# A change to a kernel

A Trainium2 kernel in Tile. Each change is traced through the code before it is run; then its result is given, and at the end why.

## The inputs

From the reference program:

~~~python
kernel_name = 'mk_sandwich_d1_jaxref_r4_e464f4'
def setup_inputs(seed: int=0):
    np.random.seed(seed)
    _w = jnp.asarray
    def _L0_attn_setup():
        import jax, jax.numpy as jnp
        import numpy as np
        EPS = 1e-06
        N_HEADS = 16
        def _stable_softmax(x):
            x_max = jax.lax.stop_gradient(jnp.max(x, axis=-1, keepdims=True))
            exp_x = jnp.exp(jnp.clip(x - x_max, -50.0, 50.0))
            return exp_x / (jnp.sum(exp_x, axis=-1, keepdims=True) + EPS)
        key = jax.random.key(seed)
        k1, k2, k3 = jax.random.split(key, 3)
        B, S, D = (2, 512, 256)
        x = jax.random.normal(k1, (B, S, D), dtype=jnp.float32)
        Wqkv = jax.random.normal(k2, (3 * D, D), dtype=jnp.float32) * 0.02
        Wout = jax.random.normal(k3, (D, D), dtype=jnp.float32) * (0.02 / np.sqrt(2))
        return {'x': x, 'Wqkv': Wqkv, 'Wout': Wout}
    _L0_attn_in = _L0_attn_setup()
    def _L0_ffn_setup():
        import jax, jax.numpy as jnp
        import numpy as np
        D_IN, D_HID = (256, 1024)
        def _ternary(key, shape):
            return jax.random.randint(key, shape, -1, 2).astype(jnp.float32)
        def _tlin(x, w, s):
            return jnp.einsum('bsi,oi->bso', x, w) * s
        key = jax.random.key(seed)
        ks = jax.random.split(key, 12)
        inv = lambda fan: 1.0 / np.sqrt(fan).astype(np.float32)
        return {'x': jax.random.normal(ks[0], (4, 512, D_IN), dtype=jnp.float32), 'w1_w': _ternary(ks[1], (D_HID, D_IN)), 'w1_s': jax.random.uniform(ks[2], (D_HID,), dtype=jnp.float32) * inv(D_IN), 'w2_w': _ternary(ks[3], (D_HID, D_IN)), 'w2_s': jax.random.uniform(ks[4], (D_HID,), dtype=jnp.float32) * inv(D_IN), 'h1_w': _ternary(ks[5], (D_HID, D_HID)), 'h1_s': jax.random.uniform(ks[6], (D_HID,), dtype=jnp.float32) * inv(D_HID), 'h2_w': _ternary(ks[7], (D_HID, D_HID)), 'h2_s': jax.random.uniform(ks[8], (D_HID,), dtype=jnp.float32) * inv(D_HID), 'w3_w': _ternary(ks[9], (D_IN, D_HID)), 'w3_s': jax.random.uniform(ks[10], (D_IN,), dtype=jnp.float32) * inv(D_HID)}
    _L0_ffn_in = _L0_ffn_setup()
    _d = {'L0_attn_x': _L0_attn_in['x'], 'L0_attn_Wqkv': _L0_attn_in['Wqkv'], 'L0_attn_Wout': _L0_attn_in['Wout'], 'L0_ffn_w1_w': _L0_ffn_in['w1_w'], 'L0_ffn_w1_s': _L0_ffn_in['w1_s'], 'L0_ffn_w2_w': _L0_ffn_in['w2_w'], 'L0_ffn_w2_s': _L0_ffn_in['w2_s'], 'L0_ffn_h1_w': _L0_ffn_in['h1_w'], 'L0_ffn_h1_s': _L0_ffn_in['h1_s'], 'L0_ffn_h2_w': _L0_ffn_in['h2_w'], 'L0_ffn_h2_s': _L0_ffn_in['h2_s'], 'L0_ffn_w3_w': _L0_ffn_in['w3_w'], 'L0_ffn_w3_s': _L0_ffn_in['w3_s']}
    _x0 = _d['L0_attn_x']
    _d['L0_attn_x'] = jax.random.normal(jax.random.fold_in(jax.random.key(seed), 1), (4, 1024, 256), dtype=_x0.dtype)
    del _x0
    return _d
~~~

## The kernel

This version passes the check below. Parts that the changes do not touch are left out, as marked.

~~~python
import math
from collections import deque
from contextlib import ExitStack
import concourse.bass as bass
import concourse.tile as tile
from concourse import mybir
from concourse.masks import make_identity
from concourse._compat import with_exitstack
F32 = mybir.dt.float32
F32R = mybir.dt.float32r
BF16 = mybir.dt.bfloat16
I32 = mybir.dt.int32
# ... lines 13 to 17 left out
HEADS = 16
DH = 16
SLOT = 32
HPG = P // SLOT
NG = HEADS // HPG
PARTS = 4
ROWS = PARTS * DH
RING = 8
TURN = 3
# ... lines 27 to 34 left out
NQ = 512
WIDE = 1024
TPQ = NQ // P
SLOTS = 4
@with_exitstack
def tile_attention_ffn_block(ctx: ExitStack, tc: tile.TileContext, x, wqk, wv, wo, w1, w1s, w2, w2s, h1, h1s, h2, h2s, w3, w3s, out):
    nc = tc.nc
    B, S, D = x.shape
    bad = ctx.enter_context(tc.tile_pool(name="flag", bufs=1)).tile([1, 1], I32, name="bad")
    tile_fast(tc, x, wqk, wv, wo, w1, w1s, w2, w2s, h1, h1s, h2, h2s, w3, w3s, out, bad)
    failed = nc.values_load(bad[0:1, 0:1], min_val=0, max_val=1 << 24)
# ... lines 46 to 54 stand in the diff
        self.minus_half = const.tile([P, TPQ], F32, name="minus_half")
        nc.vector.memset(self.minus_half, -0.5)
    def gather(self, tiles, i0=0, mv=None):
        nc = self.nc
        if mv is None:
            mv = self.small.tile([P, TPQ, 2], F32, tag="mv", name="mv", bufs=self.bufs)
        for i, t in enumerate(tiles):
            st = self.small.tile([P, 6], F32, tag="st", name="st", bufs=self.bufs)
# ... lines 63 to 72 left out
    def stats(self, tiles):
        return self.root(self.gather(tiles), len(tiles))
# ... lines 75 to 86 left out
def tile_fast(ctx: ExitStack, tc: tile.TileContext, x, wqk, wv, wo, w1, w1s, w2, w2s, h1, h1s, h2, h2s, w3, w3s, out, bad):
    nc = tc.nc
    B, S, D = x.shape
    HID = w1.shape[1]
    DC = D // P
    HC = HID // P
    NT = S // P
    NH = S // NQ
    HPT = P // DH
    GPT = HPT // HPG
    const = ctx.enter_context(tc.tile_pool(name="const", bufs=1))
    xpool = ctx.enter_context(tc.tile_pool(name="x", bufs=1))
    small = ctx.enter_context(tc.tile_pool(name="small", bufs=3))
    dram = ctx.enter_context(tc.tile_pool(name="rounded", bufs=1, space=bass.MemoryType.DRAM))
    shuffle = ctx.enter_context(tc.tile_pool(name="shuffle", bufs=2, space=bass.MemoryType.DRAM))
    xs = [xpool.tile([P, NT, D], F32, tag=f"x{b}", name=f"x{b}") for b in range(B)]
    assert EARLY == NH * P
    def pieces(h, view):
        t, n = NH + (TPQ - 1) * h, TPQ * h
        return (slice(n, n + 1), view[:, h : h + 1, :]), (slice(n + 1, n + TPQ), view[:, t : t + TPQ - 1, :])
    def load_x(b, halves=range(NH)):
        view = x[b].rearrange("(t p) d -> p t d", p=P)
        for h in halves:
            for at, tokens in pieces(h, view):
                nc.sync.dma_start(out=xs[b][:, at, :], in_=tokens)
# ... lines 112 to 124 left out
    counts = sum(w.shape[0] * w.shape[1] for w in weights.values()) // (P * WIDE)
# ... lines 126 to 133 left out
    ps = ctx.enter_context(tc.tile_pool(name="ps", bufs=3, space=PSUM))
    ps_acc = ctx.enter_context(tc.tile_pool(name="ps_acc", bufs=1, space=PSUM))
    ps_misc = ctx.enter_context(tc.tile_pool(name="ps_misc", bufs=1, space=PSUM))
    with ExitStack() as actx, ExitStack() as rctx:
        aw = actx.enter_context(tc.tile_pool(name="aw", bufs=1, side="right"))
# ... lines 139 to 154 left out
        def load_rest():
# ... lines 156 to 159 left out
            rest = [load_half(2, h) for h in range(NH)]
# ... lines 161 to 167 left out
        cq = {(w, m, k): keep.tile([P, S], F32R, name=f"c{'qk'[w]}{m}{k}") for w in range(2) for m in range(DC) for k in ("hi", "lo")}
        cv = aw.tile([P, NT, D], F32, name="cv")
        stacks = {(w, i, u): keep.tile([P, S], F32R, name=f"s{'qk'[w]}{i}{u}") for w in range(2) for i in range(2) for u in range(2)}
        vaug = []
# ... lines 172 to 176 left out
        on = [aw.tile([P, DC, NQ // SLOT, SLOT], F32, name=f"on{h}") for h in range(NH)]
# ... lines 178 to 182 left out
        work = actx.enter_context(tc.tile_pool(name="work", bufs=2, side="right"))
        def misc(name):
            return ps_misc.tile([P, NQ], F32, tag="misc", name=name)
        def round_weights(n, c):
# ... lines 187 to 196 left out
            return [Step(load, 2, False), Step(cast, 4, False)]
        made_factors = [0]
        def round_corners(n, c, x):
            st = {}
            half = NQ // 2
# ... lines 202 to 206 left out
            def store(r, k0, k1):
                nc.gpsimd.dma_start(
                    out=factors[n][k0:k1, :, c, x * half : (x + 1) * half].rearrange("k p n -> p k n").bitcast(F32),
                    in_=r.bitcast(F32).rearrange("p (k n) -> p k n", n=half)[:, : k1 - k0],
                )
            def plain():
                r = work.tile([P, WIDE], F32R, tag="wr", name="wr", bufs=1)
                nc.gpsimd.tensor_copy(r[:, 0:half], st["w"][:, 0:half])
                nc.gpsimd.tensor_copy(r[:, half : 3 * half], st["w"][:, 2 * half : 4 * half])
                store(r, 0, 3)
            def sums():
                r = work.tile([P, WIDE], F32R, tag="wr", name="wr", bufs=1)
                s1, s2, s3, s4 = (r[:, k * half : (k + 1) * half] for k in range(4))
                a11, a21, a12, a22 = (st["w"][:, k * half : (k + 1) * half] for k in range(4))
# ... lines 221 to 226 left out
            return [Step(load, 2, False), Step(plain, 3, False), Step(sums, 1, False)]
        def by_slots(o, w, i, **flags):
            for j in range(0, P, SLOT):
                nc.tensor.matmul(o[j : j + SLOT, :], w[:, j : j + SLOT], i, **flags)
# ... lines 231 to 234 left out
        def prologue(b, space, copy):
# ... lines 236 to 239 left out
                def run():
                    st["mv", h] = norms.gather(rows(h)[i : i + 2], i, st.get(("mv", h)))
                return run
            def root(h):
                def run():
                    st["ln", h] = norms.root(st["mv", h])
                return run
            def apply(h, i0):
                def run():
                    if i0 == 0:
                        st["xn"] = work.tile([P, TPQ, D], F32, tag="xn", name="xn", bufs=1)
                    for i in range(i0, i0 + 2):
                        norms.apply(st["xn"][:, i, :], rows(h)[i], st["ln", h], i)
                return run
            def transposes(h, c):
                def run():
                    if h == c == 0:
                        st["xT"] = work.tile([P, DC, S], F32, tag="xT", name=f"xT_{b}", bufs=1)
                    pt = space(f"pt_{b}_{h}_{c}")
                    for i in range(TPQ):
                        nc.tensor.transpose(pt[:, i * P : (i + 1) * P], st["xn"][:, i, c * P : (c + 1) * P], ident)
# ... lines 261 to 279 stand in the diff
                    nc.vector.scalar_tensor_tensor(lo, pp, scale, hi.bitcast(F32), ALU.mult, ALU.subtract)
                return run
            def squares(w, m, h):
                def run():
                    sq = st["sq", w, m] = work.tile([P, NQ], BF16, tag="sq", name="sq", bufs=2)
                    hi = cq[w, m, "hi"][:, h * NQ : (h + 1) * NQ].bitcast(F32)
                    nc.vector.tensor_mul(sq, hi, hi)
                return run
            def total(m):
                def run():
                    if m == 0:
                        st["norm"] = work.tile([P, NT], F32, tag="norm", name=f"norm_{b}", bufs=2)
                        st["sum"] = work.tile([P, DC], F32, tag="sum", name="sum", bufs=2)
                        st["sum2"] = work.tile([P, DC], BF16, tag="sum2", name="sum2", bufs=2)
                    t = st["sum"][:, m : m + 1]
                    nc.vector.tensor_reduce(t, cq[1, m, "hi"].bitcast(F32), AX.X, ALU.add)
                    nc.gpsimd.tensor_tensor(st["sum2"][:, m : m + 1], t, t, ALU.mult)
                return run
            def bound(m, h):
                def run():
                    pn = space(f"pn_{b}_{m}_{h}")
                    for w in range(2):
                        nc.tensor.matmul(pn[SLOT * (2 * m + w) : SLOT * (2 * m + w + 1), :], heads_bf, st["sq", w, m], start=True, stop=True)
                    own = slice(2 * SLOT * m, 2 * SLOT * (m + 1))
                    nc.vector.tensor_reduce(st["norm"][own, TPQ * h : TPQ * (h + 1)], pn[own, :].rearrange("p (t n) -> p t n", n=P), AX.X, ALU.max)
# ... lines 305 to 310 left out
            def flag():
                pr = space(f"pr_{b}")
                for i in range(2):
                    nc.tensor.matmul(pr[0:1, i * P : (i + 1) * P], st["kinds"][:, i : i + 1], ident, start=True, stop=True)
                for m in range(DC):
                    nc.tensor.matmul(pr[0:1, 2 * P + SLOT * m : 2 * P + SLOT * (m + 1)], st["sum2"][:, m : m + 1], heads_bf, start=True, stop=True)
# ... lines 317 to 322 left out
                    nc.vector.tensor_mul(bounds[:, i].rearrange("p (m n) -> p m n", m=DC), qs[:, i], top.rearrange("p (m n) -> p m n", m=DC))
                most = work.tile([1, 2], F32, tag="most", name="most", bufs=1)
                nc.vector.tensor_reduce(most, bounds, AX.X, ALU.max)
                k = counts + 2 * b
                for i, limit in enumerate((SAFE, math.log(S / FULL))):
                    limit = 0.98 * limit * limit * S * S / (1 + SPREAD)
# ... lines 329 to 336 stand in the diff
                for h in range(NH):
                    flags[m] += [Step(squares(w, m, h), 1, False, work=1) for w in range(2)] + [Step(bound(m, h), 1, work=1)]
            flags[-1] += [Step(gauge, 0, False, work=0.4), Step(flag, 1, work=2)]
            return norm, xt, qk, v, flags
        def copies(g, w, c0=0, c1=S):
            m, i = g // GPT, g % 2
            def copy(u, j, n):
                def run(queue):
                    k = "hi" if (j // 2 == 0 if w == 0 else j % 2 == 0) else "lo"
                    r = (g % GPT) * HPG * DH + (2 * u + n) * DH
                    o = n * ROWS + j * DH
                    queue.dma_start(out=stacks[w, i, u][o : o + DH, c0:c1].bitcast(F32), in_=cq[w, m, k][r : r + DH, c0:c1].bitcast(F32))
                return run
            return [copy(u, j, n) for u in range(2) for j in range(PARTS) for n in range(2)]
        def few(run_all, n):
            def some(part):
                return lambda: [run() for run in part]
            return [Step(some(run_all[i : i + n]), 1, False) for i in range(0, len(run_all), n)]
        def stack(b, g):
            outstanding.append((b, g))
            def done():
                stacked[g % 2] = b, g
                outstanding.remove((b, g))
            steps = few([lambda copy=copy: copy(nc.sync) for w in (1, 0) for copy in copies(g, w)], 4 if g < GPT or later["qk1"] == b else 6)
            steps[0].ready = lambda: g < GPT or later["qk1"] == b
            return steps + [Step(done, 0, False)]
        def slots(b, g, t0=0, t1=NT):
            def run():
                nc.gpsimd.tensor_copy(
                    vaug[g % 2][:, t0:t1, :, 0:DH], cv[:, t0:t1, HPG * DH * g : HPG * DH * (g + 1)].rearrange("p t (h e) -> p t h e", e=DH)
                )
                slotted[g % 2] = b, g, t1
            return run
        stacked, slotted, outstanding = [None] * 2, [None] * 2, []
        tiles = [(b, g, h, c, u) for b in range(B) for g in range(NG) for h in range(NH) for c in range(NT) for u in range(2)]
        def pair(k):
# ... lines 373 to 389 stand in the diff
                tops[b, g, h] = work.tile([P, 2, 2, P], F32, tag="top", name="top")
            if c:
                top = tops[b, g, h]
                nc.vector.tensor_max(top, top if c > 1 else pair(k - 2)[:, :, :, 0:P], pair(k)[:, :, :, 0:P])
        def quotients(g, h, em, o):
            o = o.rearrange("p (j s) -> p j s", s=SLOT)
            den = small.tile([P, NQ // SLOT], F32, tag="den", name="den")
            n = P // SLOT
# ... lines 398 to 401 left out
            nc.vector.tensor_mul(on[h][:, g // GPT, :, e : e + DH], o[:, :, 0:DH], den.unsqueeze(2).to_broadcast([P, NQ // SLOT, DH]))
        def divide(g, h, o, top):
            there = shuffle.tile([HPG, P, P], F32, tag="top", name="top_d")
            folded = work.tile([P, P // SLOT, P], F32, tag="folded", name="folded", bufs=1)
            nc.sync.dma_start(out=there.rearrange("i k q -> k i q"), in_=top.rearrange("p u n q -> p (u n) q"))
            def back():
                nc.sync.dma_start(out=folded, in_=there.rearrange("i (k s) q -> (i k) s q", s=P // SLOT))
# ... lines 409 to 412 left out
            def run():
                em = small.tile([P, P // SLOT], F32, tag="em", name="em")
                nc.vector.tensor_reduce(em, folded[:, 1].rearrange("p (j k) -> p j k", k=SLOT), AX.X, ALU.max)
                quotients(g, h, em, o)
            return [Step(back, 2, False), Step(fold, 2, False, work=1.2), Step(run, 1, False, work=1.4)]
        def divide_last(g, h, o, top):
            def run():
                turned = work.tile([P, P // SLOT, P], F32, tag="folded", name="turned", bufs=1)
                flat, n = top.rearrange("p u n q -> p (u n q)"), HPG * P // SLOT
                nc.vector.transpose(turned.rearrange("p s q -> p (s q)"), flat)
                nc.vector.tensor_reduce(flat[:, 0:n], turned.rearrange("p s (j k) -> p (s j) k", k=SLOT), AX.X, ALU.max)
                parts = flat[0:SLOT, n : n + n * P // SLOT].rearrange("p (k n) -> p k n", n=n)
                for k in range(P // SLOT):
                    nc.vector.tensor_copy(parts[:, k], flat[SLOT * k : SLOT * (k + 1), 0:n])
                most = flat[0:SLOT, P : P + n]
                nc.vector.tensor_reduce(most, parts.rearrange("p k n -> p n k"), AX.X, ALU.max)
                most = most.rearrange("p (i j) -> p i j", i=HPG)
                em = small.tile([P, P // SLOT], F32, tag="em", name="em")
                for i in range(HPG):
                    nc.vector.tensor_copy(em[SLOT * i : SLOT * (i + 1), :], most[:, i])
                quotients(g, h, em, o)
            return [Step(run, 1, False)]
        def ending(b, h, copy):
            st = {}
            def transposes(c):
                def run():
                    if c == 0:
                        st["oT"] = work.tile([P, DC, NQ], F32, tag="oT", name=f"oT_{b}_{h}", bufs=1)
                        st["y"] = (both if h else work).tile([P, TPQ, D], F32, tag="y", name=f"y_{b}_{h}", bufs=1)
# ... lines 442 to 452 stand in the diff
                def run():
                    st["mv"] = norms.gather([st["y"][:, j, :] for j in range(i, i + 2)], i, st.get("mv"))
                return run
            def root():
                st["ln"] = norms.root(st["mv"])
            def apply(i0):
                def run():
                    if b == B - 1 and i0 == 0:
                        st["to"] = norms.shift(st["ln"])
                    for i in range(i0, i0 + 2):
                        if b == B - 1:
                            norms.scale(st["y"][:, i, :], st["y"][:, i, :], st["to"], i)
                        else:
                            norms.apply(st["y"][:, i, :], st["y"][:, i, :], st["ln"], i)
                return run
            def residual(i):
                def run():
# ... lines 470 to 476 stand in the diff
            )
            if b < B - 1:
                return steps + [Step(lambda: side.add(tail), 0, False)]
            opened = Step(open_ffn, 0, False)
            opened.ready = lambda: not ends[b, 0][0]
            return steps + ([opened] if h == NH - 1 else []) + tail
# ... lines 483 to 500 stand in the diff
                        if step.tensor:
                            return step
                        at = slot
                        steps.pop(0)
            def next_is_heavy(self):
                step = self.next_tensor(self.slot + 1)
                return step is not None and step.heavy
            def take(self, room=math.inf, spare=0.0):
# ... lines 509 to 520 stand in the diff
                self.tired = heavy
            def flush(self):
                while any(c[0] for c in self.first + self.rest):
                    self.take()
        side = Side()
        accs, tops, ends, later = {}, {}, {}, {"qk1": None}
        def add_flags(steps):
            if later.setdefault("flags", [[]])[0]:
                later["flags"][0].extend(steps)
            else:
                later["flags"] = side.add(steps)
        def begin(b):
            if b + 1 < B:
                norm, xt, qk, v, flags = prologue(b + 1, misc, to_vector)
                def first_made():
                    later["qk"] = b + 1
                    add_flags(flags[0])
                def second_made():
                    later["qk1"] = b + 1
                    add_flags(flags[1])
                steps = norm[0] + norm[1] + xt[0]
                for i, step in enumerate(qk[0][0]):
                    steps += [step, xt[1][i]]
                steps += xt[1][TPQ // 2 :] + qk[0][1]
                for m in range(DC):
                    qk[m][0][0].ready = lambda m=m: not any(at == b and g // GPT == m for at, g in outstanding)
                xt[0][TPQ // 2].ready = lambda: later["qk1"] == later["v"] == b
# ... lines 548 to 554 stand in the diff
        def unit_end(b, g, h):
            o = both.tile([P, NQ], F32, tag="o", name="o", bufs=2)
            nc.vector.transpose(o, accs[b, g, h])
            unit = side.add((divide_last if (b, g) == (B - 1, NG - 1) else divide)(g, h, o, tops[b, g, h]), True)
            if b and not g:
# ... lines 560 to 567 stand in the diff
                return
            n, at = g + 2, b
            if n >= NG:
                n, at = n - NG, b + 1
            if b == B - 1 and g == NG - 2:
                side.add([Step(lambda q=q: load_factor(q), 2 if q else 0, False) for q in range(SLOTS // 2)])
# ... lines 574 to 580 stand in the diff
                side.add(stack(at, n))
            if g == NG - 3 and b + 1 < B:
                later["chain"][0].extend(later["rest"])
            elif g == NG - 3:
                chunks = [(n, [c]) for n in ("w1", "w2") for c in range(DC)]
                loads = [Step(lambda n=n, c=c: load_weights(n, c), 2 if n == "w1" else 1, False) for n, c in chunks]
                loads[0].ready = lambda: not later["flags"][0]
                loads[DC].ready = lambda: not outstanding
                side.add(loads)
                second = prepare(1, to_vector)
                second[-DC].ready = lambda: not outstanding
                side.add([Step(lambda: None, 3, False)] + prepare(0, to_vector) + second)
# ... lines 593 to 598 left out
        halves_of = [(b, h) for b in range(B) for h in range(NH)]
        free = deque()
        ffn = {}
        order = (0, 1, 4, 5, 2, 3, 6)
        def load_weights(n, chunks=None):
            for c in range(len(homes[n])) if chunks is None else chunks:
# ... lines 605 to 611 left out
        def open_ffn():
            actx.close()
            fb = ctx.enter_context(tc.tile_pool(name="fb", bufs=1, side="right", reuse_waits="tile"))
            free.extend((fb, f"b{i}") for i in range(14))
            w3_sb = fb.tile([P, HC, D], F32R, name="w3_sb")
# ... lines 617 to 620 left out
        def norm_steps(tiles, st):
            def gather(i):
                def run():
                    st["mv"] = norms.gather(tiles()[i : i + 2], i, st.get("mv"))
# ... lines 625 to 627 left out
            return [Step(gather(i), 1, False) for i in range(0, TPQ, 2)] + [Step(root, 0, False)]
        def prepare(n, copy):
# ... lines 630 to 633 left out
            def apply(i0):
                def run():
                    if i0 == 0:
                        st["xn"] = both.tile([P, TPQ, D], F32, tag="y", name=f"fxn_{n}", bufs=1)
                        if b:
                            st["to"] = norms.shift(st["ln"])
                    for i in range(i0, i0 + 2):
                        (norms.scale if b else norms.apply)(st["xn"][:, i, :], rows()[i], st["to" if b else "ln"], i)
                return run
            def transposes(c):
                def run():
                    pt = misc(f"fpt_{n}_{c}")
                    for i in range(TPQ):
                        nc.tensor.transpose(pt[:, i * P : (i + 1) * P], st["xn"][:, i, c * P : (c + 1) * P], ident)
                    hi, lo = (t[:, c, :] for t in x_in[h])
                    copy(hi, pt)
                    nc.vector.tensor_sub(lo, pt, hi.bitcast(F32))
                return run
            return norm_steps(rows, st) + [Step(apply(i), 1, False) for i in range(0, TPQ, 2)] + [Step(transposes(c), 1 if c else 2) for c in range(DC)]
        class Half:
            def __init__(self, name, dtype=F32):
                self.at = free.popleft()
                self.t = self.at[0].tile([P, 2, NQ], dtype, tag=self.at[1], name=name, bufs=1)
            def release(self):
                free.append(self.at)
        class Operand:
            def __init__(self, raw, drop=()):
                self.raw, self.hi, self.lo, self.drop = raw, [None] * 2, [None] * 2, drop
# ... lines 662 to 682 left out
                    p = ps.tile([P, 2, NQ], F32, tag="big", name="pg")
# ... lines 684 to 694 left out
        class Layer:
            def __init__(self, x, corner, low):
                self.x = x
                self.b11, self.b21, self.b22, self.b12 = (x[at] for at in ((0, 0), (1, 0), (1, 1), (0, 1)))
                self.t2 = []
                self.moving = [corner, low] + [Operand(raw, True) for raw in (self.t2, self.b12, self.b21, self.b11, self.b22)]
                self.moving[2].drop = False
                self.out = {}
# ... lines 703 to 705 left out
                def run():
                    self.t2.append(Half("t2"))
                    subtract(self.t2[i], self.b22[i], self.b11[i])
                return run
            def make4(self, i):
                def run():
                    subtract(self.b21[i], self.b21[i], self.t2[i])
                    self.t2[i].release()
# ... lines 714 to 720 left out
            def run(self, q, scale, extra, early):
                out, at = self.out, {}
                hi, lo = self.high, self.low
                steps = {
# ... lines 725 to 739 left out
                def space(r):
                    at[r] = ps.tile([P, 2, NQ], F32, tag="big", name="ph")
                    return at[r]
# ... lines 743 to 771 left out
                first = {}
# ... lines 773 to 800 left out
        class Tail:
            def __init__(self, b, h, z):
                self.b, self.n, self.h, self.z, self.mv = b, h * TPQ, h, z, None
# ... lines 804 to 829 left out
                    p = ps.tile([P, 2, NQ], F32, tag="big", name="pz")
# ... lines 831 to 866 left out
        class Checks:
            def __init__(self):
                self.blocks = [(w, c, rows_at_once[n]) for n, w in weights.items() for c in range(0, w.shape[0] // P, rows_at_once[n])]
                self.loaded = self.made = self.seen = 0
                self.st = {}
# ... lines 872 to 884 left out
            def run(self):
                k = self.seen
                if k < self.made:
                    nc.vector.scalar_tensor_tensor(self.st[k], self.st[k], 1.0, self.st["i", k], ALU.mult, ALU.not_equal, accum_out=misses[:, k : k + 1])
                    self.seen += 1
                    self.load()
# ... lines 891 to 895 left out
            def run():
                pn = misc("pn")
                nc.tensor.matmul(pn[0:1, 0:1], st["total"], ones, start=True, stop=True)
                nc.vector.tensor_copy(bad, pn[0:1, 0:1])
# ... lines 900 to 903 left out
        def feed_forward():
            chain = ends[B - 1, NH - 1]
            checks = Checks()
            tails = {}
            def split(o, i):
# ... lines 909 to 920 left out
            def checked(steps, casts, runs):
                for g in casts:
                    steps[g].append(checks.cast)
                for g in runs:
                    steps[g].insert(0, checks.run)
            for b in range(B):
                last = b == B - 1
                x = {}
                for at in ((0, 0), (1, 0), (0, 1), (1, 1)):
                    x[at] = []
                corner, low = Operand(x[0, 0]), Operand(x[1, 0])
                one = Layer(x, corner, low)
                steps = {g: [] for g in range(NH * HC)}
                if b == 0:
                    for g in steps:
                        steps[g].append(side.take)
                    steps[7].append(lambda: until(lambda: "fb" in ffn))
                for g, runs in tails.items():
                    steps[g] += runs
                for g, runs in (
                    (7 if b == 0 else 6, split(corner, 0)), (8 if b == 0 else 7, split(corner, 1)), (9, split(low, 0)), (11, split(low, 1)),
                    (12, [one.t1(0)]), (14, [one.make2(0)]),
                ):
                    steps[g] += runs
                if b == 1:
                    steps[6] += [checks.load, checks.load]
                if b == 1:
                    checked(steps, (11,), (13,))
                elif b:
                    checked(steps, (1, 6, 11), (3, 8, 13))
                gated(x, steps)
# ... lines 952 to 954 left out
                if b == 0:
                    for g in range(3, 12):
                        extra[g].append(side.take)
                if b:
                    checked(extra, (3, 4, 10), (5, 6, 12))
                if not last:
                    prepared(extra, prepare(2 * b + 2, to_scalar))
                if b == 0:
                    extra[5].insert(0, lambda: until(lambda: not chain[0]))
                y = one.run(q, scales["h1"], extra, early)
                until(lambda: not chain[0])
# ... lines 966 to 969 left out
                if not last:
                    prepared(extra, prepare(2 * b + 3, to_scalar))
                else:
                    for g, step in zip((8, 9), judge()):
                        extra[g].append(step.run)
                early[12] += split(ops[1, 1], 0)
                early[13] = split(ops[1, 1], 1)
                extra[13] += split(ops[0, 1], 0)
                emit([two.t1(0), two.make2(0)])
                two.run(q + 7, scales["h2"], extra, early)
                tails = finish(b, ops, {0: split(ops[0, 1], 1)})
            assert checks.seen == len(checks.blocks)
            side.flush()
        alone = True
        def first_space(name):
            return ps.tile([P, 2, NQ], F32, tag="big", name=name)[:, 0, :] if alone else misc(name)
        def first_copy(*args):
            (to_scalar if alone else to_vector)(*args)
        norm, xt, qk, v, flags = prologue(0, first_space, first_copy)
        queues = [nc.scalar] + [nc.gpsimd, nc.sync] * 3 + [nc.gpsimd]
        idle = misc("idle")
        for _ in range(WARM):
            nc.tensor.matmul(idle, zeros[:, 0:P], zeros, start=True, stop=True)
        normalise = [steps[: TPQ // 2] for steps in xt]
        for step in norm[0] + normalise[0] + norm[1]:
            step.run()
        for h in range(NH):
            for step in xt[h][TPQ // 2 :]:
                step.run()
# ... lines 999 to 1005 stand in the diff
                    for step in normalise[h + 1]:
                        step.run()
        stacked[0] = 0, 0
        v[0].run()
        alone = False
        load_x(1)
        early = [v[1], Step(slots(0, 0, 0, NT // 2), 0, False)]
        side.add(early + v[2:] + [Step(slots(0, 0), 0, False), Step(slots(0, 1), 0, False)] + sum(qk[1], []) + [Step(lambda: later.update(qk1=0, v=0), 0, False), Step(lambda: add_flags(flags[0] + flags[1]), 0, False)])
# ... lines 1014 to 1020 stand in the diff
                exponentials(k)
                made = k + 1
# ... lines 1023 to 1042 stand in the diff
                    if n < len(tiles):
                        break
# ... lines 1045 to 1051 stand in the diff
            load_factor(q)
        rctx.close()
        fa = ctx.enter_context(tc.tile_pool(name="fa", bufs=1, reuse_waits="tile"))
        free.extend((fa, f"a{i}") for i in range(8))
        feed_forward()
@with_exitstack
def tile_general(ctx: ExitStack, tc: tile.TileContext, x, wqk, wv, wo, w1, w1s, w2, w2s, h1, h1s, h2, h2s, w3, w3s, out):
    nc = tc.nc
    B, S, D = x.shape
    HID = w1.shape[1]
    DC = D // P
    HC = HID // P
    NT = S // P
    NH = S // NQ
    const = ctx.enter_context(tc.tile_pool(name="gconst", bufs=1))
    small = ctx.enter_context(tc.tile_pool(name="gsmall", bufs=3))
    work = ctx.enter_context(tc.tile_pool(name="gwork", bufs=2))
    one = ctx.enter_context(tc.tile_pool(name="gone", bufs=1))
    ps = ctx.enter_context(tc.tile_pool(name="gps", bufs=2, space=PSUM))
    ps_acc = ctx.enter_context(tc.tile_pool(name="gps_acc", bufs=1, space=PSUM))
    ps_misc = ctx.enter_context(tc.tile_pool(name="gps_misc", bufs=2, space=PSUM))
# ... lines 1073 to 1075 left out
    extra = ident.rearrange("p (i j) -> p i j", j=SLOT)[:, :, DH]
# ... lines 1077 to 1082 left out
    sel_head = const.tile([HEADS, HEADS, SLOT], F32, name="sel_head")
    nc.vector.tensor_copy(sel_head, ident[0:HEADS, 0:HEADS].unsqueeze(2).to_broadcast([HEADS, HEADS, SLOT]))
    negmax = const.tile([P, TPQ, P], F32, name="negmax")
    nc.vector.memset(negmax, 0.0)
    vaug = const.tile([P, NT, HEADS, SLOT], F32, name="gvaug")
    nc.gpsimd.memset(vaug, 0.0)
    nc.gpsimd.memset(vaug[:, :, :, DH : DH + 1], 1.0)
    wqk_sb = const.tile([P, DC, 2, NG, P], F32, name="gwqk")
    wv_sb = const.tile([P, DC, D], F32, name="gwv")
    wo_sb = const.tile([P, NG, D], F32, name="gwo")
    w3_sb = const.tile([P, HC, D], F32, name="gw3")
    w3s_sb = const.tile([P, D], F32, name="gw3s")
# ... lines 1095 to 1103 left out
    def misc(name):
        return ps_misc.tile([P, NQ], F32, tag="misc", name=name)
    def rows(t, h):
        return [t[:, i, :] for i in range(h * TPQ, (h + 1) * TPQ)]
    def transposed(o, src):
        st = norms.stats(src)
        pts = [misc("gpt") for _ in range(DC)]
        for i, t in enumerate(src):
            xn = work.tile([P, D], F32, tag="xn", name="gxn")
# ... lines 1113 to 1118 left out
        st = norms.stats([y[:, i, :] for i in range(TPQ)])
# ... lines 1120 to 1122 left out
    def attend(xb, h, g, k, q):
        for i in range(HPG):
            r = slice(SLOT * i, SLOT * i + DH)
            for t in range(TPQ):
                s = ps.tile([P, 2, NQ], F32, tag="big", name="gm")
# ... lines 1128 to 1135 left out
        acc = ps_acc.tile([P, NQ], F32, tag="acc", name="gacc")
# ... lines 1137 to 1139 left out
                s = ps.tile([P, 2, NQ], F32, tag="big", name="gs")
# ... lines 1141 to 1152 left out
    def attention(xb):
# ... lines 1154 to 1156 left out
        for t in range(NT):
            pv = misc("gpv")
# ... lines 1159 to 1161 left out
        qk = {}
        for w in range(2):
            for g in range(NG):
                t = qk[w, g] = one.tile([P, NH, NQ], F32, tag=f"qk{w}{g}", name="gqk")
                for h in range(NH):
                    pp = misc("gpp")
# ... lines 1168 to 1173 left out
        for h in range(NH):
# ... lines 1175 to 1186 left out
            for i in range(TPQ):
                py = misc("gpy")
# ... lines 1189 to 1226 left out
def kernel(**inputs):
# ... lines 1228 to 1231 left out
    B, S, D = a["attn_x"].shape
# ... lines 1233 to 1257 left out
~~~

## The check

Each version is built for the chip and then run in the instruction-level simulator with its race detector on. The run must end, and the outputs must be finite and agree with the reference within bounds. A version can fail by a data race, a semaphore race, a deadlock, NaN or inf, wrong values, a read of memory that it has not written, or a refusal by the build. The simulator fills memory that was never written with NaN and refuses most reads of bytes that still belong to an earlier tile. Tile gives a tile its slot at its first write; tiles of one tag take their slots in the order in which the code first writes them, while other ready work may be reordered; a deadlock over slots is found when the kernel is built.

## Change 1, to the kernel above

~~~diff
--- before.py
+++ after.py
@@ -46,9 +46,9 @@
     with tc.If(failed > 0):
         tile_general(tc, x, wqk, wv, wo, w1, w1s, w2, w2s, h1, h1s, h2, h2s, w3, w3s, out)
 class Step:
-    def __init__(self, run, gap=0, tensor=True, heavy=False, work=0):
-        self.run, self.gap, self.tensor, self.heavy, self.work = run, gap, tensor, heavy, work
-        self.ready, self.patient = lambda: True, heavy
+    def __init__(self, run, gap=0, tensor=True, heavy=False, work=0, split=False):
+        self.run, self.gap, self.tensor, self.heavy, self.work, self.split = run, gap, tensor, heavy, work, split
+        self.ready = lambda: True
 class Norms:
     def __init__(self, nc, const, small):
         self.nc, self.small, self.bufs = nc, small, 3
@@ -261,19 +261,26 @@
                     copy(st["xT"][:, c, h * NQ : (h + 1) * NQ], pt)
                 return run
             def values(t0):
-                def run():
-                    pv = space(f"pv_{b}_{t0}").rearrange("p (t d) -> p t d", d=D)
-                    for i in range(2):
+                def run(*parts):
+                    if 0 in parts:
+                        st["pv"] = space(f"pv_{b}_{t0}").rearrange("p (t d) -> p t d", d=D)
+                    pv = st["pv"]
+                    for i in parts:
                         for c in range(DC):
                             by_slots(pv[:, i, :], st["xT"][:, c, (t0 + i) * P : (t0 + i + 1) * P], wv_sb[:, c, :], start=c == 0, stop=c == DC - 1)
-                    copy(cv[:, t0 : t0 + 2, :], pv)
+                    if 1 in parts:
+                        copy(cv[:, t0 : t0 + 2, :], pv)
                 return run
             def project(w, m, h):
-                def run():
-                    pp = space(f"p{w}_{b}_{m}_{h}")
-                    for c in range(DC):
+                def run(*parts):
+                    if 0 in parts:
+                        st["pp"] = space(f"p{w}_{b}_{m}_{h}")
+                    pp = st["pp"]
+                    for c in parts:
                         heads = wqk_sb[:, c, w, HPT * m : HPT * (m + 1), :].rearrange("p h d -> p (h d)")
                         by_slots(pp, heads, st["xT"][:, c, h * NQ : (h + 1) * NQ], start=c == 0, stop=c == DC - 1)
+                    if 1 not in parts:
+                        return
                     hi, lo = (cq[w, m, k][:, h * NQ : (h + 1) * NQ] for k in ("hi", "lo"))
                     scale = 1.0 if w else 1.0 / math.sqrt(DH)
                     to_scalar(hi, pp, scale)
@@ -329,8 +336,8 @@
                     nc.vector.tensor_scalar(misses[0:1, k + i : k + i + 1], most[:, i : i + 1], limit, 0.0, ALU.is_le, ALU.is_equal)
             norm = [[Step(gather(h, i), 1, False, work=1.6) for i in range(0, TPQ, 2)] + [Step(root(h), 0, False, work=0.3)] for h in range(NH)]
             xt = [[Step(apply(h, i), 1, False, work=1.2) for i in range(0, TPQ, 2)] + [Step(transposes(h, c), 1 if c else 2, work=1) for c in range(DC)] for h in range(NH)]
-            qk = [[[Step(project(w, m, h), 1, heavy=True, work=1) for w in (1, 0)] for h in range(NH)] for m in range(DC)]
-            v = [Step(values(t), 1, heavy=b > 0, work=1) for t in range(0, NT, 2)]
+            qk = [[[Step(project(w, m, h), 1, work=1, split=True) for w in (1, 0)] for h in range(NH)] for m in range(DC)]
+            v = [Step(lambda run=values(t): run(0, 1), 1, heavy=b > 0, work=1) for t in range(0, NT, 2)]
             flags = []
             for m in range(DC):
                 flags.append([Step(total(m), 1, False, work=1.7)])
@@ -373,17 +380,20 @@
             return ring[k // 2 % len(ring)]
         def exponentials(k):
             b, g, h, c, u = tiles[k]
-            assert stacked[g % 2] == (b, g)
+            if stacked[g % 2] != (b, g): raise AssertionError(('stack', k, b, g, h, c, stacked))
             s = ps.tile([P, 2, NQ], F32, tag="big", name="s")
             for a in range(2):
                 r = slice(ROWS * a, ROWS * (a + 1))
                 nc.tensor.matmul(s[:, a, :], stacks[1, g % 2, u][r, c * P : (c + 1) * P], stacks[0, g % 2, u][r, h * NQ : (h + 1) * NQ], start=True, stop=True)
             nc.scalar.activation(pair(k)[:, u], s, AF.Exp)
-        def weigh(k, acc):
+        def weigh(k, acc, q0=0, q1=NQ):
             b, g, _, c, _ = tiles[k]
-            assert slotted[g % 2][:2] == (b, g) and c < slotted[g % 2][2]
+            if not( slotted[g % 2][:2] == (b, g) and c < slotted[g % 2][2]): raise AssertionError(('slot', k, b, g, h, c, slotted))
             for i in range(HPG):
-                nc.tensor.matmul(acc[SLOT * i : SLOT * (i + 1), :], vaug[g % 2][:, c, i, :], pair(k)[:, i // 2, i % 2, :], start=c == 0, stop=c == NT - 1)
+                nc.tensor.matmul(
+                    acc[SLOT * i : SLOT * (i + 1), q0:q1], vaug[g % 2][:, c, i, :], pair(k)[:, i // 2, i % 2, q0:q1],
+                    start=c == 0 and q0 == 0, stop=c == NT - 1, skip_group_check=True,
+                )
         def rise(k):
             b, g, h, c, _ = tiles[k]
             if c == 1:
@@ -442,11 +452,15 @@
                     nc.vector.transpose(st["oT"][:, c, :], on[h][:, c].rearrange("p j s -> p (j s)"))
                 return run
             def project(t0):
-                def run():
-                    py = misc(f"py_{b}_{h}_{t0}").rearrange("p (t d) -> p t d", d=D)
-                    for i in range(2):
+                def run(*parts):
+                    if 0 in parts:
+                        st["py"] = misc(f"py_{b}_{h}_{t0}").rearrange("p (t d) -> p t d", d=D)
+                    py = st["py"]
+                    for i in parts:
                         for c in range(DC):
                             by_slots(py[:, i, :], st["oT"][:, c, (t0 + i) * P : (t0 + i + 1) * P], wo_sb[:, c, :], start=c == 0, stop=c == DC - 1)
+                    if 1 not in parts:
+                        return
                     (copy if b == B - 1 else to_scalar)(st["y"][:, t0 : t0 + 2, :], py)
                 return run
             def gather(i):
@@ -470,7 +484,9 @@
                     xr = xs[b][:, h * TPQ + i : h * TPQ + i + 2, :]
                     nc.vector.tensor_add(xr, xr, st["y"][:, i : i + 2, :])
                 return run
-            steps = [Step(transposes(c), 1, False, work=0.7) for c in range(DC)] + [Step(project(t), 2, heavy=True) for t in range(0, TPQ, 2)]
+            steps = [Step(transposes(c), 1, False, work=0.7) for c in range(DC)] + [Step(lambda run=project(t): run(0, 1), 2, heavy=True) for t in range(0, TPQ, 2)]
+            before = (b, h - 1) if h else (b - 1, NH - 1)
+            steps[0].ready = lambda: before not in ends or not any(step.tensor for step in ends[before][0])
             tail = (
                 [Step(gather(i), 1, False, work=1.6) for i in range(0, TPQ, 2)] + [Step(root, 0, False, work=0.3)]
                 + [Step(apply(i), 2 if b == B - 1 and not i else 1, False, work=1.2) for i in range(0, TPQ, 2)] + [Step(residual(i), 1, False, work=1) for i in range(0, TPQ, 2)]
@@ -483,18 +499,19 @@
         class Side:
             def __init__(self):
                 self.first, self.rest, self.slot = [], [], 0
-                self.room = 0.0
-                self.tired = False
+                self.room, self.open, self.tired = 0.0, None, False
             def add(self, steps, first=False):
                 chain = [list(steps), self.slot]
                 (self.first if first else self.rest).append(chain)
                 return chain
             def due(self, chain, slot, free):
                 step = chain[0][0] if chain[0] else None
-                if not step or slot - chain[1] < step.gap or step.tensor and not free:
+                if not step or slot - chain[1] < step.gap or step.tensor and not (free and self.open in (None, chain)):
                     return None
-                return step if step.ready() and not (step.patient and self.tired) else None
+                return step if step.ready() and not (step.heavy and self.tired) else None
             def next_tensor(self, slot):
+                if self.open:
+                    return self.open[0][0]
                 for steps, at in self.first + self.rest:
                     steps = list(steps)
                     while step := self.due((steps, at), slot, True):
@@ -509,12 +526,19 @@
                 self.slot += 1
                 free, heavy = True, False
                 step = self.next_tensor(self.slot)
-                self.room = min(self.room, 0.5) + room - (step.work - step.heavy if step else 0)
+                self.room = min(self.room, 0.5) + room - (step.work if step and not step.heavy else 0)
                 for chain in self.first + self.rest:
                     while (step := self.due(chain, self.slot, free)) and (step.tensor or not step.work or self.room > spare):
                         chain[0].pop(0)
                         chain[1] = self.slot
-                        step.run()
+                        if step.split:
+                            step.run(0)
+                            chain[0].insert(0, Step(lambda run=step.run: run(1), 1, work=step.work))
+                            self.open = chain
+                        else:
+                            if step.tensor and self.open is chain:
+                                self.open = None
+                            step.run()
                         free = free and not step.tensor
                         heavy = heavy or step.heavy
                         self.room -= 0 if step.tensor else step.work
@@ -548,7 +572,7 @@
                 v = v + [Step(lambda: later.update(v=b + 1), 0, False)]
                 qk1 = sum(qk[1], [])
                 for step in qk1:
-                    step.gap, step.patient = 2, False
+                    step.gap = 2
                 qk1 = qk1 + [Step(second_made, 0, False)]
                 later["rest"] = [Step(lambda: side.add([Step(lambda: None, 5, False)] + qk1), 0, False)] + v
                 later["chain"] = side.add([Step(lambda: None, 0 if b else 4, False)] + steps + [Step(first_made, 0, False)])
@@ -560,8 +584,6 @@
                 unit[0][-1].ready = lambda: not any(step.tensor for step in ends[b - 1, h][0])
             if g == NG - 1:
                 last = ending(b, h, to_scalar if (b, h) == (B - 1, NH - 1) else to_vector)
-                for step in last:
-                    step.patient = False
                 unit[0].extend(last)
                 ends[b, h] = unit
             if h < NH - 1:
@@ -574,7 +596,7 @@
             if at < B:
                 put = Step(slots(at, n), 0, False)
                 if at > b:
-                    assert later["qk"] == at
+                    if later['qk'] != at: raise AssertionError(('qk', b, g, [len(c[0]) for c in side.first+side.rest]))
                     later["chain"][0].append(put)
                 else:
                     put.run()
@@ -999,7 +1021,7 @@
             for w, step in zip((1, 0), qk[0][h]):
                 if (h, w) == (0, 0):
                     compact(0)
-                step.run()
+                step.run(0, 1)
                 for i, copy in enumerate(copies(0, w, h * NQ, (h + 1) * NQ)):
                     copy(queues[i % len(queues)])
                 if w and h + 1 < NH:
@@ -1014,7 +1036,7 @@
         begin(0)
         side.add(stack(0, 1) + few(load_rest(), 1))
         side.add([s for k in blocks for s in round_weights(*k)] + [s for k in corners for s in round_corners(*k)])
-        made = seen = weighed = 0
+        made = seen = weighed = half = 0
         def make(end):
             nonlocal made
             for k in range(made, min(end, weighed + RING, len(tiles))):
@@ -1023,20 +1045,28 @@
         while weighed < len(tiles):
             n = end = made
             end += TURN
-            before, risen = weighed, seen
+            risen = seen
             make(end)
             if made == len(tiles):
                 n = made
             for k in range(seen, n - 1, 2):
                 rise(k)
                 seen += 2
-            if n - weighed >= 4 and made - weighed + TURN - 2 <= RING and tiles[weighed][3] != NT - 2 and side.next_is_heavy():
-                n = weighed + 2
-            while weighed + 2 <= n:
+            halves = TURN if n - weighed < TURN + 2 else TURN + 1
+            if halves == TURN and made - weighed + half + TURN - 2 <= RING and tiles[weighed][3] != NT - 2 and side.next_is_heavy():
+                halves = TURN - 1
+            side.tired = side.tired or halves > TURN
+            while halves and weighed + 2 <= n:
                 b, g, h, c, _ = tiles[weighed]
-                if c == 0:
+                if c == 0 and not half:
                     accs[b, g, h] = ps_acc.tile([P, NQ], F32, tag="acc", name="acc")
-                weigh(weighed, accs[b, g, h])
+                q0 = NQ // 2 * half
+                q1 = NQ if half or halves > 1 else NQ // 2
+                weigh(weighed, accs[b, g, h], q0, q1)
+                halves -= (q1 - q0) // (NQ // 2)
+                half = int(q1 < NQ)
+                if half:
+                    break
                 weighed += 2
                 if c == NT - 1:
                     unit_end(b, g, h)
@@ -1045,7 +1075,6 @@
             make(end)
             if weighed < len(tiles):
                 left = 2 * (NT - tiles[weighed][3])
-                side.tired = side.tired or weighed - before >= 4
                 room = ROOM - (seen - risen) / 2 - (tiles[weighed][3] == 0)
                 side.take(room, 2.0 if left <= min(4, made - weighed) else 0.0)
         for q in range(SLOTS // 2, SLOTS):
~~~

### Trace

1. The diff, hunk by hunk.
- `Step`: gains `split`, loses `patient`. Python state only.
- Prologue `values`, `project`: take `*parts`; the PSUM tile moves into `st["pv"]`, `st["pp"]` (tag "misc" in `ps_misc`, bufs=1, or tag "big").
- `qk` steps become `split=True` and not heavy; `v` runs `run(0, 1)`.
- `exponentials`, `weigh`: asserts reworded; `weigh` takes columns `q0:q1` of `acc`, `start=c == 0 and q0 == 0`, `skip_group_check=True`.
- `ending.project`: `*parts`, `st["py"]`, called whole; `steps[0].ready` is new.
- `Side`: `open` chain, `due`, `next_tensor`, `take`.
- `begin`, `unit_end`: `patient` lines dropped; an assert reworded.
- Start-up: `step.run(0, 1)`.
- Main loop: `half`, `halves`; `side.tired` is set earlier.

2. Numbers. S=1024, D=256, NT=8, NH=2, NG=4, DC=2, HPG=4, NQ=512. `acc` is [128, 512] fp32, 2 KiB, one bank. `tiles` has 4·4·2·8·2 = 512 entries, 16 per unit. `pair(k)` is `ring[k // 2 % len(ring)]`.

3. The halves loop, `TURN`=3. Turn 1: n=0, `make(3)`, `halves`=3, `weighed + 2 <= n` fails. Turn 2: n=3, made=6; c=0, half=0, so `q1 = NQ`, a whole pair, halves=1, weighed=2; 4 <= 3 fails. Turn 3: n=6, `make(9)` reaches min(9, 2+8)=9; n − weighed = 4 < 5, halves=3 (the cut needs 9−2+0+1 = 8 <= 8 and a heavy step): pair 2 whole, halves=1; then 6 <= 6, pair 4 columns 0:256, half=1, break. Turn 4: n=9, made=12, n − weighed = 5, halves=4: pair 4 columns 256:512, halves=3, weighed=6; pair 6 whole, halves=1; 10 <= 9 fails. `halves` cannot go negative: a whole pair needs `halves > 1`, a second half costs 1. At the end `n = made` = 512 and each turn spends its halves until weighed=512. Each pair covers 0:512 exactly once.

4. Does a split at c=0 lose the accumulation? First half: four matmuls, quadrant i each, `start=True`, columns 0:256. The Trainium skill, "PSUM — Partial Sum Buffer", states that a first matmul clears the bits of the whole 2 KiB bank on the quadrants it writes, and that a later matmul overwrites where the bit is clear. So columns 256:512 are clear; the second half has q0=256, `start=False`, and overwrites. At c=1 all 512 columns add. `if c == 0 and not half` keeps a second `acc` tile from being made between halves. No other tensor lives in that bank, so no other start clears it. This is the skill's idiom of disjoint columns with one start.

5. A split at c=7: the first half breaks before `weighed += 2`, so `unit_end` and its `nc.vector.transpose(o, accs[...])` come only after the second half. The early `stop` on half one has no effect by the same page. The group check is waived by `skip_group_check=True`; its signature is not printed.

6. Can `make` overwrite a ring entry whose second half is pending? `make` stops at `weighed + RING`, and `weighed` stays on the pair while half=1. With weighed=4, k runs to 11, pairs 2..5, four pairs; pair 2's entry is next written by k=12 if the ring holds four pairs. The ring's creation is left out. The bound `min(end, weighed + RING, len(tiles))` protects the entry.

7. `rise` against `unit_end`. `rise` runs over `range(seen, n - 1, 2)`, so all pairs below n are risen before any is weighed; `tops[b, g, h]` is complete at `unit_end`. A new `top` (bufs=2) is written at c=1 of the next unit, with n at most 8 past `weighed`; the cut to two halves is barred at `tiles[weighed][3] == NT - 2`.

8. The split `project` holds the single "misc" slot across turns. `take` runs `run(0)`: `space(...)`, four slot matmuls with `start=c == 0`; it sets `self.open = chain` and `free=False`. The inserted step has gap 1, `tensor=True`. Can another "misc" tile be written in between? `due` refuses a tensor step unless `self.open in (None, chain)`. Users of `space`/`misc`: prologue `transposes`, `values`, `bound`, `flag`, `ending.project`, `prepare.transposes`, all built as tensor steps (`Step(bound(m, h), 1, work=1)`, `Step(flag, 1, work=2)`). Non-tensor steps shown (`squares`, `total`, `divide`) use `work` and `small`. `gauge`, `fold` and lines 398 to 401 are left out. Next `take`: slot − chain[1] = 1 meets the gap, `ready` is the default, heavy is False; earlier chains cannot spend `free`, since their tensor steps are refused. `run(1)` then adds c=1 with `start=False` onto bits set by part 0, evacuates `hi`, `lo`, and `open` is cleared. The hold lasts one turn.

9. Shared key `st["pp"]`: `qk1` and `steps` are different chains of one prologue, but part 0 and part 1 are never separated by another tensor step (step 8), so part 1 reads its own tile. `ready` on `qk[m][0][0]` is tested at part 0, earlier than the `cq` write in part 1; a `stack` for batch b group m is queued before and only removed, so the condition still holds a turn later. For batch 0, `qk[0]` runs directly as `step.run(0, 1)`; `qk[1]` runs after `alone = False`, on "misc".

10. The new `steps[0].ready`. Tag "oT" has bufs=1. The `ending` transposes steps default to `tensor=False` here (`1, False`), and write `oT`; the previous ending's `project` steps read it. `before` is computed per call, so the lambda binds correctly. For (0,0), `before` = (−1,1) is not in `ends`. For (b,1) it waits until no tensor step remains in `ends[b,0][0]`, the same list that `take` pops. Those projects are heavy and now wait on `tired`; `self.tired = heavy` resets at the end of each `take`, so in `flush` they run on alternate slots. This gate closes the "oT" slot cycle that the delay would open. Tag "y" for h=0 and h=1 lies in different pools, and the gate `unit[0][-1].ready` for `on[h]` remains.

11. Timing of side work. Each batch has 8 split projections, each now two tensor slots instead of one heavy slot, so 8 more steps over about 128/3 ≈ 43 turns per batch. Against that, those of `qk[0]` no longer wait on `tired`. The build-time conditions are `later['qk'] != at` at the end of unit (b, 2, 1), `stacked`, and `slotted`. Tensor slots before the first: 4 transposes and 8 projection parts plus gaps, within about 32 turns, shared with `ending` and `flags`. `ROOM` is left out, so the exact slot count cannot be formed; the printed counts leave margin, narrower for `qk1` before group 2's stack of the next batch. Late readers of `xT` are guarded by `later["qk1"] == later["v"] == b`, and `put` is appended behind `v` in the chain.

12. Weighing. No new SBUF or PSUM space, no new engine operand; Tile orders the bank between TensorE and the readers. The riskiest new access would be a `start=False` second half at c=0, closed by the bank-wide clear from `start=c == 0 and q0 == 0`; next is the held "misc" tile, closed by `self.open in (None, chain)`. What remains possible is a scheduling assert at build, then a slot deadlock from shifted side steps; neither is shown by the printed lines. The forecast is a pass.

Verdict before the run: it passes the check (chance of passing: 62 in 100).

### Result

The version passed the check.

## Why change 1 passed

A near version deadlocked:

~~~text
DeadlockException: Deadlock detected!
Tile oT_0_1_2241 (needed by I-2243, InstStreamTranspose from kernel.py::452) is waiting for a slot of tag 'oT' of pool 'work' (bufs=1); all of that tag's slots are held by oT_0_0_2030.
Tile s_2304 (needed by I-2305, InstMatmult from kernel.py::387) is waiting for a slot of tag 'big' of pool 'ps' (bufs=3); all of that tag's slots are held by s_2283, s_2296, s_2300.
If the tiles on a line above must be live at the same time, raise bufs= for their tag or give some of them another tag.
  line 1281, in kernel: with tile.TileContext(nc) as tc:
~~~

From that version to this one:

~~~diff
--- before.py
+++ after.py
@@ -486,4 +486,6 @@
                 return run
             steps = [Step(transposes(c), 1, False, work=0.7) for c in range(DC)] + [Step(lambda run=project(t): run(0, 1), 2, heavy=True) for t in range(0, TPQ, 2)]
+            before = (b, h - 1) if h else (b - 1, NH - 1)
+            steps[0].ready = lambda: before not in ends or not any(step.tensor for step in ends[before][0])
             tail = (
                 [Step(gather(i), 1, False, work=1.6) for i in range(0, TPQ, 2)] + [Step(root, 0, False, work=0.3)]
~~~

The weak place is tag "oT" in `work`, bufs=1. The change drops `step.patient = False` from `unit_end` and tests `step.heavy and self.tired` in `due`, so the heavy `project` steps of `ending`, which read `st["oT"]`, can now be deferred. The `transposes` steps are `Step(transposes(c), 1, False, work=0.7)`, not tensor steps, so neither `tired` nor `open` holds them back.

In the near version the transpose into `oT_0_1_2241` (I-2243) was emitted while `oT_0_0_2030` held the only slot. The rest of the cycle is likely this: VectorE stalls on I-2243; the exponentials need `ring` entries that later VectorE work (`rise`) still reads; `s_2283`, `s_2296`, `s_2300` stay held; matmul I-2305 waits for a "big" slot ahead of the `project` matmuls that would free `oT_0_0_2030`.

The deciding rule comes from the message and the code: with one slot, the next tile's first write must be emitted after the last reader of the held tile if that reader waits on work behind the write. The lines `before = ...` and `steps[0].ready = ...` enforce it: the first transpose of (b, h) waits until `ends[before][0]` holds no tensor step, so both `project` steps are already emitted. The earlier kernel cleared `patient` on these steps, so `tired` never delayed them. The run on a chip: not run.

The trace in hindsight. Step 10 decided it: it named the "oT" slot, the deferred heavy projects and the gate that the near version lacked. Step 8's "The hold lasts one turn" stands: the inserted step has gap 1, is not heavy, is a tensor step and so needs no room, and is the only tensor step that `due` admits while `open` is set, so the next `take` runs it. Step 8's list of users of `misc` leaves out `judge`, which runs only in the last feed-forward batch. Steps 5, 6, 8 and 11 rested on left-out lines (the `skip_group_check` signature, the ring's size, `gauge` and `fold`, `ROOM`). The pass settles step 11's asserts at build, and step 3's column split in the simulator only.

To carry over. When a change lets the readers of a bufs=1 tile be emitted later, check that the next tile of that tag cannot have its first write emitted before those readers, above all when writer and readers sit in different chains and on different engines.
